# A change to a kernel

A Trainium2 kernel in raw Bass. Each change is traced through the code before it is run; then its result is given, and at the end why.

## The inputs

The reference program's inputs, by name, type and shape:

~~~text
x: float32 [1250, 512]
src: int32 [20000]
dst: int32 [20000]
edge_attr_8: float32 [20000, 8]
edge_type_2: int32 [20000]
edge_weight: float32 [20000]
L0_gnn_weight: float32 [512, 512]
L0_gnn_bias: float32 [512]
L1_gnn_basis1: float32 [30, 512, 512]
L1_gnn_att1: float32 [2, 30]
L1_gnn_gate_w1: float32 [2, 512, 1]
L1_gnn_root1: float32 [512, 512]
L1_gnn_bias1: float32 [512]
L1_gnn_basis2: float32 [30, 512, 512]
L1_gnn_att2: float32 [2, 30]
L1_gnn_gate_w2: float32 [2, 512, 1]
L1_gnn_root2: float32 [512, 512]
L1_gnn_bias2: float32 [512]
L2_gnn_W: float32 [512, 512]
L2_gnn_b: float32 [512]
L3_gnn_Wq: float32 [512, 512]
L3_gnn_bq: float32 [512]
L3_gnn_Wk: float32 [512, 512]
L3_gnn_bk: float32 [512]
L3_gnn_Wv: float32 [512, 512]
L3_gnn_bv: float32 [512]
L3_gnn_Wo: float32 [512, 512]
L3_gnn_bo: float32 [512]
~~~

## The kernel

This version passes the check below. Parts that the changes do not touch are left out, as marked.

~~~python
from contextlib import ExitStack
import concourse.bass as bass
from concourse import mybir
F32 = mybir.dt.float32
F16 = mybir.dt.float16
BF16 = mybir.dt.bfloat16
I32 = mybir.dt.int32
ALU = mybir.AluOpType
ACT = mybir.ActivationFunctionType
AX = mybir.AxisListType
P = 128
NODES = 1250
NT = -(-NODES // P)
NN = NT * P
D = 512
FT = D // P
EDGES = 20000
EC = 125
CH = EDGES // EC
HALF = CH // 2
HEADS = 8
DK = D // HEADS
BASES = 30
BJ = BASES * FT
RELS = 2
EPS = 1e-5
CW = 32
TT = NN // CW
MA = 4
MH = CW * MA
# ... lines 31 to 36 left out
RB = 256
# ... lines 38 to 49 left out
ZF = 40
ZS = 2
ZE = 14
ZB = 16
def gnn_resnorm(nc, a, out):
    ctx = ExitStack()
    with ctx:
        def sb(name, shape, dt):
            return ctx.enter_context(nc.sbuf_tensor(name, shape, dt))
        def sem(name):
            return ctx.enter_context(nc.semaphore(name))
        def dram(name, shape, dt):
            return nc.dram_tensor(name, shape, dt, kind="Internal").ap()
        bias_d = dram("bias_d", (DUMP + GC * P, HEADS), F32)
        w_d = [dram(f"w_d{i}", (RELS * FT, P, 2, D), F16) for i in range(2)]
        tab_d = dram("tab_d", (1, TT), I32)
        key_d = dram("key_d", (1, EDGES), F32)
        max_d = dram("max_d", (QUADS, NT * 4, P), F16)
        XX = sb("XX", [P, NT * D + FT * NN], F32)
        X = XX[:, 0:NT * D].rearrange("p (k f) -> p k f", k=NT)
        XT = XX[:, NT * D:].rearrange("p (f n) -> p f n", f=FT)
        R1 = sb("R1", [P, 2 * NT * NN], F16)
        R2 = sb("R2", [P, NT * NN], F32)
        R3 = sb("R3", [P, RELS * FT * NN], F32)
        W = sb("W", [P, 3, FT, D], F32)
        ident = sb("ident", [P, P], F32)
        ident16 = sb("ident16", [P, P], F16)
        ones = sb("ones", [P, P], F32)
        ones16 = sb("ones16", [P, P], F16)
        b16 = sb("b16", [P, 2, D], F16)
        attbd = sb("attbd", [P, 2, RELS, FT], F32)
        stat = sb("stat", [P, 16], F32)
        gw16 = sb("gw16", [P, 2, 2, FT, RELS], F16)
        gate = sb("gate", [P, NT, RELS], F32)
        qkb = sb("qkb", [DK, 2, HEADS], F32)
        w_b = W[:, :, :, :].rearrange("p a b c -> p (a b c)")
        r1 = R1[:, :]
        r1f = R1[:, :].bitcast(F32)
        r2 = R2[:, :]
# ... lines 89 to 95 stand in the diff
        assert HOTS * NN // 2 + 4 * NN <= RELS * FT * NN
        o = 0
        def in_w(n):
            nonlocal o
            o += n
            assert o <= 3 * FT * D
            return w_b[:, o - n:o]
        ah = [in_w(NN) for b in range(2)]
        al = [in_w(NN // 2).bitcast(F16) for b in range(2)]
        key = in_w(CH)
        base = in_w(TT).rearrange("p (t u) -> p t u", u=4)
        iota16 = in_w(NN // 2).bitcast(F16)
        tab = in_w(TT)[0:1, :].bitcast(I32)
        assert o >= 2 * FT * D
        zero = in_w(NN)
        more = zero.bitcast(F16).rearrange("p (s r) -> p s r", s=MORE)
        o = 0
        def tmp(n):
            nonlocal o
            o += n
            assert o <= NT * NN
            return r1f[:, o - n:o]
        src_i = tmp(CH).bitcast(I32)
        dst_i = tmp(CH).bitcast(I32)
        typ_i = tmp(CH).bitcast(I32)
        wgt = tmp(CH)
        dcm_i = tmp(2 * EC).bitcast(I32).rearrange("p (g e) -> p g e", g=2)
        dcm = tmp(2 * EC).rearrange("p (g e) -> p g e", g=2)
        ext = tmp(4)
        diag4 = tmp(4 * HALF).rearrange("p (q c) -> p q c", q=4)
        crow = tmp(4 * HALF)
        ramp = tmp(CH)
        inside = tmp(CH)
        cond = tmp(CH)
        val = tmp(CH)
        bound = tmp(2)
        lohi = tmp(2)
        tabi = tmp(3).bitcast(I32)
        upper = tmp(TT)
        attin = tmp(2 * RELS)
        jmask = tmp(FT)
        jp = tmp(2)
        jpi = tmp(2).bitcast(I32)
        visits = tmp(1)
        rowf = tmp(CH)
        parts_i = tmp(CH).bitcast(I32)
        parts = tmp(CH)
        part_col = tmp(CH)
        over = tmp(CH)
# ... lines 145 to 155 stand in the diff
        SUP = r3[:, 0:NT * D].bitcast(F16).rearrange("p (q k f) -> p q k f", q=2, k=NT)
        Z = r3.bitcast(F16).rearrange("p (r q k f) -> p r q k f", r=RELS, q=2, k=NT)
        basis = [region[:, at:at + 8 * D].rearrange("p (s t n) -> p s t n", s=2, t=4)
                 for region, at in ((r3, NT * D), (r2, 8 * D))]
        wst = [region[:, at:at + 4 * D].bitcast(F16).rearrange("p (g h q n) -> p g h q n", g=2, q=2, h=2)
               for region, at in ((w_b, 0), (r2, 16 * D))]
        def whole(at):
            return r2[:, at:at + FT * D].rearrange("p (f n) -> p f n", f=FT)
        SPLITS = [(whole(0), 2), (whole(2 * FT * D), 2), (whole(3 * FT * D), 0), (whole(4 * FT * D), 1),
                  (whole(0), 2), (whole(FT * D), 0)]
        o = 5 * FT * D
        HT = r2[:, o:o + D]
        o += D
        bhl = r2[:, o:o + BC * HEADS].bitcast(F16).rearrange("p (c m) -> p c m", c=BC)
        o += BC * HEADS
        bramp = r2[:, o:o + GC * EC // 2].bitcast(F16)
        BM = r2[:, 0:GC * BC * EC // 2].bitcast(F16).rearrange("p (c e) -> p c e", c=BC)
        BMW = r2[:, GC * BC * EC // 2:GC * BC * EC].bitcast(F16).rearrange("p (c e) -> p c e", c=BC)
        BK = r2[:, FT * D:FT * D + 2 * BC * EC].rearrange("p (s n) -> p s n", s=2)
        o = FT * D
        def tmp2(n):
            nonlocal o
            o += n
            assert o <= 2 * FT * D
            return r2[:, o - n:o]
        bsrc_c = tmp2(2 * EC).bitcast(I32).rearrange("p (g e) -> p g e", g=2)
        bdst_c = tmp2(2 * EC).bitcast(I32).rearrange("p (g e) -> p g e", g=2)
        bsrc_t = tmp2(CH).bitcast(I32)
        bdst_t = tmp2(CH).bitcast(I32)
        bsf = tmp2(2 * EC).rearrange("p (g e) -> p g e", g=2)
        bdf = tmp2(2 * EC).rearrange("p (g e) -> p g e", g=2)
        btf = tmp2(CH)
        o = 2 * HEADS * NN // 2 + NN // 2 + RB
        def kept(n):
            nonlocal o
            o += n
            assert o <= NT * NN
            return r2[:, o - n:o]
        attr = kept(CH * HEADS).rearrange("p (c h) -> p c h", h=HEADS)
# ... lines 195 to 212 left out
        def halves(region, slot, n):
            return region[0:n, slot * HEADS * NN // 2:(slot + 1) * HEADS * NN // 2].bitcast(F16).rearrange(
                "p (h n) -> p h n", h=HEADS)
        QHH = halves(r2, 0, P)
        QL = halves(r2, 1, DK + 1)
        KHL = halves(r3, 0, P)
# ... lines 219 to 224 left out
        mxT = r1f[:, o1 + 160:o1 + 160 + P].bitcast(F16).rearrange("p (q n) -> p q n", q=QUADS)
# ... lines 226 to 233 left out
        junk = r2[:, o2:o2 + NN // 2].bitcast(F16)
        negative = r2[0:DK, o2 + NN // 2 + P:o2 + NN // 2 + P + DK // 2].bitcast(F16)
# ... lines 236 to 242 left out
        PS = ctx.enter_context(nc.psum_tensor("PS", [P, 8, 512], F32))
# ... lines 244 to 256 left out
        own_made = sem("own_made")
# ... lines 258 to 260 left out
        built = sem("built")
        evicted = sem("evicted")
        stored = [sem(f"stored{j}") for j in range(4)]
        a_built = sem("a_built")
# ... lines 265 to 267 left out
        x_pad = sem("x_pad")
# ... lines 269 to 358 left out
        def tile_ranges(eng, t4):
            ap = tab[:, bass.ds(t4 * 4, 4)]
# ... lines 361 to 390 left out
        def TURNED(i):
            return PS[:, 2 * (i % 3):2 * (i % 3) + 2, :].rearrange("p a b -> p (a b)").bitcast(F16)
# ... lines 393 to 401 left out
        def _(sp):
# ... lines 403 to 405 left out
            sp.dma_start(typ_i, a["type_t"]).then_inc(edges_in, 16)
            sp.dma_start(wgt, a["weight_t"]).then_inc(edges_in, 16)
            for i in range(2):
                sp.dma_start(attin[0:BJ, RELS * i:RELS * (i + 1)], a[f"att{i + 1}_r"]).then_inc(edges_in, 16)
                sp.dma_start(gw[:, i, :, :], a[f"gate_w{i + 1}_t"].rearrange("p (t r) -> p t r", r=RELS)).then_inc(
                    edges_in, 16)
            sp.dma_start(qkb[:, 0, :], a["bq_t"]).then_inc(edges_in, 16)
            sp.dma_start(qkb[:, 1, :], a["bk_t"]).then_inc(edges_in, 16)
            sp.wait_ge(brow_zero, 1)
            for n, name in enumerate(BIASES):
                sp.dma_start(brow[32 * (n % 4):32 * (n % 4) + 2, n // 4, :],
                             a[name].rearrange("(u n) -> u n", u=1).broadcast_to([2, D])).then_inc(edges_in, 16)
            sp.wait_ge(tab_out, 1)
            sp.dma_start(tab_d[0, :].rearrange("(t k) -> t k", k=1), tabi[0:TT, 0:1]).then_inc(tab_out, 16)
            sp.wait_ge(tab_out, 17)
            sp.dma_start(tab, tab_d).then_inc(tab_in, 16)
            for t in range(TT):
                k, j = divmod(t, 4)
                if j == 0 and k >= 2:
                    sp.wait_ge(a0_made, k - 1)
                sp.wait_ge(evicted, t + 3)
                for r in range(RELS):
                    sp.dma_start(CT[32 * j:32 * j + 32, r, k, :], stage16[32 * r:32 * r + 32, j, 0:NN]).then_inc(
                        stored[j], 16)
                sp.dma_start(al[k % 2][32 * j:32 * j + 32, :], stage16[64:96, j, 0:NN]).then_inc(stored[j], 16)
                sp.dma_start(ah[k % 2][32 * j:32 * j + 32, :], stage[96:128, j, :]).then_inc(stored[j], 16)
            def load_basis(m):
                layer, s = divmod(m, MIXES)
                sp.dma_start(basis[layer][:, m % 2, :, :].rearrange("p c n -> p (c n)"),
                             a[f"basis{layer + 1}_s"][s]).then_inc(basis_in[m % 2], 16)
            def mixed(m):
                if m % MIXES < MIXES - 2:
                    sp.wait_ge(w_done, m + 1)
                    load_basis(m + 2)
            def weights_in(layer):
                for r in range(RELS):
                    for q in range(2):
                        sp.dma_start(W16[:, r, q, :, :],
                                     w_d[layer][FT * r:FT * (r + 1), :, q, :].rearrange("j p n -> p j n")).then_inc(
# ... lines 445 to 451 stand in the diff
            sp.wait_ge(zero_out, 16 * ZS)
            sp.dma_start(W0.rearrange("p t n -> p (t n)"), a["W0"]).then_inc(w0_in, 16)
            sp.wait_ge(x_pad, 1)
            sp.dma_start(X[0:LAST, NT - 1, :], a["x"][(NT - 1) * P:NODES, :]).then_inc(x_in[3], 16)
            for j in range(4):
                sp.wait_ge(stored[j], 64 * (NT + 1))
            for m in range(2):
                load_basis(m)
            for m in range(MIXES):
                mixed(m)
            sp.wait_ge(a0_made, NT)
            sp.wait_ge(w_stored, 64 * MIXES // 2)
            weights_in(0)
            sp.wait_ge(o_done, NT)
            load_whole(0, "root1")
            sp.dma_start(bdst_c[0:HALF, :, :], a["dst_c"].rearrange("(g c) e -> c g e", g=2)).then_inc(b_in, 16)
            sp.dma_start(bsrc_c[0:HALF, :, :], a["src_c"].rearrange("(g c) e -> c g e", g=2)).then_inc(b_in, 16)
            sp.dma_start(bdst_t, a["dst_t"]).then_inc(b_in, 16)
            sp.dma_start(bsrc_t, a["src_t"]).then_inc(b_in, 16)
            sp.dma_start(attr, a["attr_t"]).then_inc(b_in, 16)
            for m in range(2):
                load_basis(MIXES + m)
            sp.wait_ge(keyc_made, 1)
            sp.dma_start(key_d[0, :].rearrange("(g c e) -> c g e", g=2, e=EC), bdf[0:HALF, :, :]).then_inc(key_out, 16)
            sp.wait_ge(key_out, 16)
            sp.wait_ge(bkey_made, 1)
            def load_keys(b):
                sp.dma_start(BK[:, b % 2, :],
                             key_d[:, b * BC * EC:(b + 1) * BC * EC].broadcast_to([P, BC * EC])).then_inc(
                                 k_in[b % 2], 16)
            for b in range(2):
                load_keys(b)
            for i in range(NT):
                sp.wait_ge(bm_made, i + 1)
                load_keys(i + 2)
                if i < 8:
                    for m in range(4):
                        mixed(MIXES + 4 * i + m)
            sp.wait_ge(w_stored, 64 * MIXES)
# ... lines 491 to 535 left out
                sp.wait_ge(x_made, 3 * NT + i + 1)
                sp.dma_start(out[i * P:i * P + n, :], X[0:n, i, :]).then_inc(out_sem, 16)
            sp.wait_ge(out_sem, 16 * NT)
        @block.gpsimd
        def _(pool):
            pool.memset(brow, 0.0).then_inc(brow_zero, 1)
            pool.iota(iota16, [[1, NN]], base=0, channel_multiplier=0,
                      allow_small_or_imprecise_dtypes=True).then_inc(const, 1)
            pool.iota(pidx[:, :], [[0, 1]], base=0, channel_multiplier=1,
                      allow_small_or_imprecise_dtypes=True).then_inc(const, 1)
            pool.iota(jpi[:, 0:1], [[0, 1]], base=0, channel_multiplier=1).then_inc(const, 1)
            pool.memset(ident[:, :], 0.0).then_inc(const, 1)
            pool.memset(ident16[:, :], 0.0).then_inc(const, 1)
            pool.memset(upper[:, :], 1.0).then_inc(const, 1)
            pool.memset(ones[:, :], 1.0).then_inc(const, 1)
            pool.memset(ones16[:, :], 1.0).then_inc(const, 1)
            pool.memset(eps, EPS).then_inc(const, 1)
            pool.wait_ge(const, 9)
            for m in (ident, ident16):
                pool.affine_select(out=m[:, :], in_=m[:, :], compare_op=ALU.not_equal, fill=1.0,
                                   base=0, pattern=[[-1, P]], channel_multiplier=1).then_inc(const, 1)
            pool.affine_select(out=upper, in_=upper, compare_op=ALU.is_ge, fill=0.0,
                               base=0, pattern=[[1, TT]], channel_multiplier=-1).then_inc(const, 1)
            pool.memset(zero, 0.0).then_inc(zero_made, 1)
            pool.wait_ge(zero_made, 1)
            def zeros(n):
                cells = bias_d[0:DUMP, :].rearrange("(n p s) h -> n p (s h)", n=ZF, p=P)
                if n < ZS:
                    pool.dma_start(cells[n].rearrange("p (a b) -> p a b", b=NN),
                                   zero.rearrange("p (u n) -> p u n", u=1).broadcast_to([P, 2, NN])).then_inc(
                                       zero_out, 16)
                else:
                    pool.dma_start(cells[n], cells[0]).then_inc(zero_out, 16)
            for n in range(ZS):
                zeros(n)
            pool.wait_ge(zero_out, 16 * ZS)
            for n in range(ZS, ZE):
                zeros(n)
            for k in range(NT):
# ... lines 575 to 581 stand in the diff
            for n in range(ZE + ZB, ZF):
                zeros(n)
            pool.iota(bramp, [[-1, GC * EC]], base=GC * EC, channel_multiplier=0,
                      allow_small_or_imprecise_dtypes=True).then_inc(bramp_made, 1)
            pool.wait_ge(zero_out, 16 * ZF)
            for b in range(BATCHES):
                if b == BATCHES - 1:
                    pool.wait_ge(loops_out, NT)
                    pool.memset(KH[DK:DK + 1, :, :], MSCALE).then_inc(kone_made, 1)
                pool.wait_ge(bsl_made, b + 1)
                for c in range(b * BC, (b + 1) * BC):
                    if c and c % GC == 0:
                        pool.wait_ge(scattered, 16 * c)
                    pool.indirect_dma_start(bias_d, bass.IndirectOffsetOnAxis(ap=idx[0:EC, c:c + 1], axis=0),
                                            attr[0:EC, c, :], None, bounds_check=DUMP + GC * P - 1, oob_is_err=True,
                                            compute_op=ALU.add).then_inc(scattered, 16)
        CONST = 12
        EDGE_LOADS = 11 + len(BIASES)
        @block.vector
        def _(dve):
            V = nc.vector
            chain = [0]
            def step(ins):
                chain[0] += 1
                ins.then_inc(vs, 1)
                dve.wait_ge(vs, chain[0])
            dve.sem_inc(more_made, CH)
            dve.wait_ge(const, CONST)
            dve.wait_ge(edges_in, 16 * EDGE_LOADS)
            step(V.tensor_copy(dcm[0:HALF, :, :], dcm_i[0:HALF, :, :]))
            V.tensor_reduce(ext[0:HALF, 0:2], dcm[0:HALF, :, :], AX.X, ALU.min)
            step(V.tensor_reduce(ext[0:HALF, 2:4], dcm[0:HALF, :, :], AX.X, ALU.max))
            for q in range(4):
                ins = V.tensor_scalar(diag4[0:HALF, q, :], ident[0:HALF, 0:HALF], ext[0:HALF, q:q + 1], None, ALU.mult)
            ins.then_inc(ready, 1)
            step(V.tensor_scalar(flat(base[0:EC, :, :]), iota16[0:EC, 0:TT], float(NN), None, ALU.mult))
            V.tensor_scalar(bound[0:TT, 0:1], pidx[0:TT, :], float(CW), None, ALU.mult)
            step(V.tensor_scalar(bound[0:TT, 1:2], pidx[0:TT, :], float(CW), float(CW - 1), ALU.mult, ALU.add))
            step(V.tensor_scalar(ramp[0:TT, :], iota16[0:TT, 0:CH], -1.0, float(CH), ALU.mult, ALU.add))
            dve.wait_ge(ext_t, 1)
            step(V.tensor_copy(crow[0:TT, :], mm_out(0, 4 * HALF, TT)))
            step(V.tensor_scalar(inside[0:TT, :], crow[0:TT, 0:CH], bound[0:TT, 1:2], None, ALU.is_le))
            step(V.scalar_tensor_tensor(cond[0:TT, :], crow[0:TT, CH:2 * CH], bound[0:TT, 0:1], inside[0:TT, :],
                                        ALU.is_ge, ALU.mult))
            step(V.tensor_tensor(val[0:TT, :], cond[0:TT, :], ramp[0:TT, :], ALU.mult))
            step(V.tensor_reduce(lohi[0:TT, 0:1], val[0:TT, :], AX.X, ALU.max))
            step(V.tensor_scalar(lohi[0:TT, 0:1], lohi[0:TT, 0:1], -1.0, float(CH), ALU.mult, ALU.add))
            step(V.tensor_scalar(lohi[0:TT, 0:1], lohi[0:TT, 0:1], float(CH - FIXED - 1), None, ALU.min))
            step(V.tensor_scalar(ramp[0:TT, :], iota16[0:TT, 0:CH], 1.0, None, ALU.add))
            step(V.tensor_tensor(val[0:TT, :], cond[0:TT, :], ramp[0:TT, :], ALU.mult))
            step(V.tensor_reduce(lohi[0:TT, 1:2], val[0:TT, :], AX.X, ALU.max))
            step(V.scalar_tensor_tensor(lohi[0:TT, 1:2], lohi[0:TT, 0:1], float(FIXED + 1), lohi[0:TT, 1:2], ALU.add, ALU.max))
            V.scalar_tensor_tensor(visits[0:TT, :], lohi[0:TT, 1:2], -float(FIXED), lohi[0:TT, 0:1], ALU.add,
                                   ALU.subtract).then_inc(ready, 1)
            step(V.tensor_copy(rowf[0:EC, :], src_i[0:EC, :]))
            dve.wait_ge(ext_t, 2)
            step(V.tensor_tensor(bound[0:TT, 0:1], PS[0:TT, 3, 0:1], lohi[0:TT, 1:2], ALU.subtract))
            step(V.tensor_scalar(bound[0:TT, 0:1], bound[0:TT, 0:1], float(CH), None, ALU.add))
            V.tensor_copy(tabi[0:TT, 0:1], bound[0:TT, 0:1])
            V.tensor_copy(tabi[0:TT, 1:2], lohi[0:TT, 0:1])
            step(V.tensor_copy(tabi[0:TT, 2:3], visits[0:TT, :]))
            for k in range(2):
                step(V.tensor_scalar(tabi[0:TT, 0:1], tabi[0:TT, 0:1], 8, None, ALU.logical_shift_left))
                step(V.tensor_tensor(tabi[0:TT, 0:1], tabi[0:TT, 0:1], tabi[0:TT, k + 1:k + 2], ALU.bitwise_or))
            V.tensor_copy(inside[0:TT, 0:1], visits[0:TT, :]).then_inc(tab_out, 1)
            step(V.tensor_copy(part_col[0:EC, :], dst_i[0:EC, :]))
            step(V.tensor_scalar(parts_i[0:EC, :], part_col[0:EC, :], 1.0 / CW, None, ALU.mult))
            step(V.tensor_copy(parts[0:EC, :], parts_i[0:EC, :]))
            step(V.scalar_tensor_tensor(part_col[0:EC, :], parts[0:EC, :], -float(CW), part_col[0:EC, :], ALU.mult,
                                        ALU.add))
            for test, by in ((ALU.is_lt, -1.0), (ALU.is_ge, 1.0)):
                edge = 0.0 if by < 0 else float(CW)
                step(V.tensor_scalar(over[0:EC, :], part_col[0:EC, :], edge, by, test, ALU.mult))
                step(V.tensor_tensor(parts[0:EC, :], parts[0:EC, :], over[0:EC, :], ALU.add))
# ... lines 656 to 675 stand in the diff
            step(V.tensor_copy(jp[:, 0:1], jpi[:, 1:2]))
            step(V.tensor_scalar(jmask, iota16[:, 0:FT], jp[:, 0:1], None, ALU.is_equal))
            for i in range(2 * RELS):
                V.tensor_scalar(attbd[0:BJ, i // RELS, i % RELS, :], jmask[0:BJ, :], attin[0:BJ, i:i + 1],
                                None, ALU.mult)
            step(V.tensor_reduce(lowrow, ident[:, :].rearrange("p (g u) -> p g u", u=32)[:, :, 1], AX.X, ALU.add))
            step(V.tensor_scalar(lowrow, lowrow, -1.0, None, ALU.mult))
            step(V.tensor_copy(b16[:, :, :], brow))
            V.scalar_tensor_tensor(b16[:, :, :], b16[:, :, :], lowrow, brow, ALU.mult, ALU.add).then_inc(b16_made, 1)
            dve.wait_ge(zero_out, 16 * ZS)
            dve.wait_ge(own_made, 1)
            dve.wait_ge(b16_made, 1)
            dve.wait_ge(tab_in, 16)
            def make(rng, t4, j):
                lo, hi, off = rng
                def fixed(m):
                    V.tensor_scalar(hot[0:EC, FIXED * (j % 2) + m, :], iota16[0:EC, :], base[0:EC, bass.ds(t4, 1), j],
                                    key[0:EC, bass.ds(lo + m, 1)], ALU.add, ALU.is_equal).then_inc(hot_made, 1)
                dve.wait_ge(built, t4 * 4 + (j + 1))
                fixed(0)
                with dve.Fori(lo + FIXED, hi) as c:
                    v = c + off
                    dve.wait_ge(more_used, v + 1)
                    V.tensor_scalar(flat(more[0:EC, bass.ds(v & (MORE - 1), 1), :]), iota16[0:EC, :],
                                    base[0:EC, bass.ds(t4, 1), j], key[0:EC, bass.ds(c, 1)], ALU.add,
                                    ALU.is_equal).then_inc(more_made, 1)
                for m in range(1, FIXED):
                    fixed(m)
            def asum(k, b):
                for j in range(4):
                    dve.wait_ge(stored[j], (k + 2) * 64)
                V.tensor_tensor(ah[b], ah[b], al[b], ALU.add).then_inc(asum_made, 1)
            def a0_low(k, b):
                dve.wait_ge(a0h_made, k + 1)
                V.tensor_tensor(flat(A16[:, 1, bass.ds(k, 1), :]), ah[b], flat(A16[:, 0, bass.ds(k, 1), :]),
                                ALU.subtract).then_inc(a0_made, 1)
            def windows(t4, lag, b):
                rngs = tile_ranges(dve, t4)
                make(rngs[0], t4, 0)
# ... lines 715 to 729 left out
            V.tensor_tensor(A16[:, 1, NT - 2, :], ah[0], A16[:, 0, NT - 2, :], ALU.subtract).then_inc(a0_made, 1)
# ... lines 731 to 734 left out
            V.tensor_tensor(A16[:, 1, NT - 1, :], ah[1], A16[:, 0, NT - 1, :], ALU.subtract).then_inc(a0_made, 1)
            def turned_low(n, i):
                dve.wait_ge(xth_made, (n - 1) * NT + i + 1)
                V.tensor_tensor(XT16[:, 1, :, i * P:(i + 1) * P],
                                PS[:, 6 + i % 2, :].rearrange("p (a b) -> p a b", a=FT),
                                XT16[:, 0, :, i * P:(i + 1) * P], ALU.subtract).then_inc(xt_made, 1)
            def mixed_low(m):
                layer, h = m // MIXES, m % 2
                dve.wait_ge(wh_made, m + 1)
                V.tensor_tensor(wst[layer][:, m // 2 % 2, h, 1, :], mm_out(MIXED(m), D), wst[layer][:, m // 2 % 2, h, 0, :],
                                ALU.subtract).then_inc(wl_made, 1)
            def split_low(n):
                src, slot = SPLITS[n]
                dve.wait_ge(w16h_made, n + 1)
                V.tensor_tensor(W16[:, slot, 1, :, :], src, W16[:, slot, 0, :, :], ALU.subtract).then_inc(w16_made, 1)
            def norm(s, i):
# ... lines 751 to 753 left out
                if s == 3:
                    V.scalar_tensor_tensor(x, z, dis[:, i:i + 1], x, ALU.mult, ALU.add).then_inc(o_used, 1)
# ... lines 756 to 762 left out
                V.tensor_scalar(x, x, mv[:, 0:1], rstd, ALU.subtract, ALU.mult).then_inc(x_made, 1)
                dve.wait_ge(x_made, NORMS[s] * NT + i + 1)
            def z_low(s, k):
                for r in range(ZRELS[s]):
# ... lines 767 to 769 left out
                    V.scalar_tensor_tensor(Z[:, r, 1, k, :], mm_out(zi % 2, D), scale, Z[:, r, 0, k, :], ALU.mult,
                                           ALU.subtract).then_inc(zl_made, 1)
            dve.wait_ge(evicted, TT + 2)
            V.memset(PS[:, 2, :], 0.0)
            V.memset(PS[:, 5, :], 0.0).then_inc(ps_zero, 1)
            for i in range(NT + 2):
                if i >= 2:
                    dve.wait_ge(suph_made, i - 1)
                    V.tensor_tensor(SUP[:, 1, i - 2, :], mm_out(i % 2, D), SUP[:, 0, i - 2, :],
                                    ALU.subtract).then_inc(sup_made, 1)
# ... lines 780 to 789 left out
            for k in range(1, NT):
                z_low(1, k)
                if k == 2:
# ... lines 793 to 795 left out
                    V.scalar_tensor_tensor(bdf[0:HALF, :, :], bdf[0:HALF, :, :], float(NN), bsf[0:HALF, :, :],
                                           ALU.mult, ALU.add).then_inc(keyc_made, 1)
                    V.tensor_copy(bkey[0:EC, :], bdst_t[0:EC, :])
                    step(V.tensor_copy(btf[0:EC, :], bsrc_t[0:EC, :]))
                    V.scalar_tensor_tensor(bkey[0:EC, :], bkey[0:EC, :], float(NN), btf[0:EC, :],
                                           ALU.mult, ALU.add).then_inc(bkey_made, 1)
                if k == 3:
                    V.tensor_reduce(bmax[0:EC, :], attr[0:EC, :, :].rearrange("p c h -> p h c"), AX.X,
                                    ALU.max).then_inc(bmax_made, 1)
                    for e in range(GC):
                        V.tensor_scalar(own_ramp[:, e:e + 1], pidx, -1.0, float((GC - e) * EC), ALU.mult, ALU.add)
                    for e in range(GC):
                        V.tensor_scalar(own_dump[:, e:e + 1], pidx, float(DUMP + e * P), None, ALU.add)
                if k == 5:
# ... lines 810 to 812 left out
                    V.tensor_scalar(diag8[0:HEADS, :], ident[0:HEADS, 0:HEADS], bmax1[0:HEADS, :], None,
                                    ALU.mult).then_inc(bdiag_made, 1)
                if k == 7:
                    dve.wait_ge(bmb_done, 1)
                    V.tensor_tensor(attr[0:EC, :, :], attr[0:EC, :, :],
                                    PS[0:EC, 6, 0:HEADS].rearrange("p (u h) -> p u h", u=1).broadcast_to(
                                        [EC, CH, HEADS]), ALU.subtract).then_inc(bdiff_made, 1)
            def matched(b, lows=()):
# ... lines 821 to 829 left out
                V.tensor_tensor(BM[0:EC, :, :].rearrange("p (g i) e -> p g i e", i=GC),
                                BK[0:EC, b % 2, :].rearrange("p (g u e) -> p g u e", u=1, e=GC * EC).broadcast_to(four),
                                bkey[0:EC, cs].rearrange("p (g i u) -> p g i u", i=GC, u=1).broadcast_to(four),
                                ALU.is_equal).then_inc(bm_made, 1)
                dve.wait_ge(bm_made, b + 1)
                low()
                step(V.tensor_tensor(BMW[0:EC, :, :], BM[0:EC, :, :],
                                     bramp[0:EC, :].rearrange("p (u e) -> p u e", u=1).broadcast_to(
                                         [EC, BC, GC * EC]), ALU.mult))
# ... lines 839 to 841 left out
                step(V.tensor_scalar(bhl[0:EC, :, 0:HEADS], attr[0:EC, cs, :], BSCALE, None, ALU.mult))
                V.scalar_tensor_tensor(bhl[0:EC, :, HEADS:], attr[0:EC, cs, :], BSCALE, bhl[0:EC, :, 0:HEADS],
                                       ALU.mult, ALU.subtract).then_inc(bhl_made, 1)
                V.tensor_tensor(notrep[0:EC, :].rearrange("p (g i) -> p g i", i=GC),
                                first[0:EC, :].rearrange("p (g i) -> p g i", i=GC),
                                own_ramp[0:EC, :].rearrange("p (u i) -> p u i", u=1).broadcast_to([EC, BC // GC, GC]),
                                ALU.not_equal)
                step(V.tensor_tensor(moved[0:EC, :].rearrange("p (g i) -> p g i", i=GC),
                                     own_dump[0:EC, :].rearrange("p (u i) -> p u i", u=1).broadcast_to(
                                         [EC, BC // GC, GC]),
                                     bkey[0:EC, cs].rearrange("p (g i) -> p g i", i=GC), ALU.subtract))
                step(V.tensor_tensor(moved[0:EC, :], moved[0:EC, :], notrep[0:EC, :], ALU.mult))
# ... lines 854 to 901 left out
            V.tensor_scalar(negative, ident16[0:DK, 0:DK], -1.0, None, ALU.mult).then_inc(negative_made, 1)
            for i in range(NT):
                norm(3, i)
                blk = CT[:, 0, i, i * P:(i + 1) * P]
                V.tensor_tensor(blk, blk, ident16[:, :], ALU.subtract).then_inc(loops_out, 1)
# ... lines 907 to 912 left out
            def neighbours(i):
                dve.wait_ge(mt_done, i + 1)
                V.tensor_scalar(nmask[:, i, 0:NODES], TURNED(i)[:, 0:NODES], 0.0, -BIG, ALU.is_equal, ALU.mult).then_inc(
# ... lines 916 to 925 left out
            def max_kept(q):
                mxf = mx[:, q, :, :].rearrange("p a b -> p (a b)")
                V.scalar_tensor_tensor(mxk[:, q, :], mxf, -BIG / 10, mxf, ALU.is_gt, ALU.mult).then_inc(mxk_made, 1)
            def max_turned(q):
                dve.wait_ge(mxt_done, q + 1)
                V.tensor_scalar(mxT[0:NT * 4, q, :], mm_out(BANK_OF("m", q), P, NT * 4), -1.0 / MSCALE, None, ALU.mult).then_inc(
# ... lines 932 to 944 left out
            def weigh(n):
# ... lines 946 to 950 left out
                V.scalar_tensor_tensor(p, p, BIG,
                                       BR[t % NB].rearrange("p (r h) -> p h r", h=HEADS)[:, 4 * q:4 * q + 4, 0:w],
                                       ALU.min, ALU.mult).then_inc(p_made, 1)
# ... lines 954 to 964 left out
            def divided(rb, q):
# ... lines 966 to 970 left out
                V.tensor_tensor(y, y, rden[:, q, 0:w].rearrange("p (u r) -> p u r", u=1).broadcast_to([P, 2, w]),
                                ALU.mult).then_inc(y_made, 1)
# ... lines 973 to 978 left out
            def normalised(k, lo, hi):
                dve.wait_ge(std4_made, k + 1)
                step(V.reciprocal(rstds[:, lo:hi], rstds[:, lo:hi]))
                for i in range(lo, hi):
                    V.tensor_scalar(X[:, i, :], X[:, i, :], mvs[:, i, 0:1], rstds[:, i:i + 1], ALU.subtract,
                                    ALU.mult).then_inc(x_made, 1)
# ... lines 985 to 1006 left out
        def _(act):
            S = nc.scalar
# ... lines 1009 to 1012 left out
            def a0_high(k, b):
                act.wait_ge(asum_made, k + 1)
                S.activation(flat(A16[:, 0, bass.ds(k, 1), :]), ah[b], ACT.Copy).then_inc(a0h_made, 1)
            def group(t4, b=None):
                for j in range(4):
                    act.wait_ge(built, t4 * 4 + (j + 3))
# ... lines 1019 to 1164 left out
            def high_part(g):
# ... lines 1166 to 1168 left out
                for e in range(2):
                    h = 2 * o_ + e
                    ins = S.activation((QHH, KHL)[which][0:DK, h, lo:hi],
                                       PS[DK * e:DK * (e + 1), BANK_OF("q", g), 0:hi - lo],
                                       ACT.Identity, bias=qkb[:, which, h:h + 1])
                ins.then_inc(qkh_made, 1)
            def low_part(g):
# ... lines 1176 to 1178 left out
                for e in range(2):
                    h = 2 * o_ + e
                    low = KHL[DK:P, h, lo:hi] if which else QL[0:DK, h, lo:hi]
                    ins = S.activation(low, PS[DK * e:DK * (e + 1), BANK_OF("q", g), 0:hi - lo], ACT.Identity,
                                       bias=qkb[:, which, h:h + 1])
                ins.then_inc(qkl_made, 1)
# ... lines 1185 to 1206 left out
            act.wait_ge(s_used, NT * HEADS)
            def y_kept(rb, q):
                n = rb * QUADS + q
                act.wait_ge(pv_done, QUADS * NT * rb + QUADS * (NT - 1) + q + 1)
                w = width(rb)
                S.activation(yT[:, 2 * q:2 * q + 2, rb * RB:rb * RB + w],
                             PS[:, 4 + q, :].rearrange("p (e r) -> p e r", e=2)[:, :, 0:w], ACT.Copy).then_inc(y_read, 1)
            for n in range(STEPS):
                rb, m = divmod(n, QUADS * NT)
                act.wait_ge(st_done, n + 1)
                if n >= 4:
                    act.wait_ge(pv_done, n - 3)
                w = width(rb)
                S.activation(ER[:, n % 4, :].rearrange("p (h r) -> p h r", h=4)[:, :, 0:w],
                             PS[:, 2 * (n % 2):2 * (n % 2) + 2, :].rearrange("p a (e r) -> p (a e) r", e=2)[:, :, 0:w],
                             ACT.Exp, scale=DK ** -0.5).then_inc(e_made, 1)
                if rb and m in (0, 1):
                    y_kept(rb - 1, m)
            for q in range(QUADS):
                y_kept(NRB - 1, q)
            def deviations(k, lo, hi):
                act.wait_ge(stats_made, hi)
                S.activation(rstds[:, lo:hi], mvs[:, lo:hi, 1], ACT.Sqrt, bias=eps).then_inc(std4_made, 1)
            deviations(0, 0, 2 * (NRB - 1))
            deviations(1, 2 * (NRB - 1), NT)
        @block.tensor
        def _(pe):
            T = nc.tensor
            pe.wait_ge(const, CONST)
            pe.wait_ge(ready, 1)
            T.matmul(mm_out(0, 4 * HALF, TT), ones[0:HALF, 0:TT], diag4[0:HALF, :, :].rearrange("p a b -> p (a b)"),
                     start=True, stop=True).then_inc(ext_t, 1)
            pe.wait_ge(ready, 2)
            T.matmul(mm_out(3, 1, TT), upper[0:TT, :], visits[0:TT, :], start=True, stop=True).then_inc(ext_t, 1)
            pe.sem_inc(more_used, CH + MORE)
            pe.sem_inc(built, 2)
            pe.wait_ge(tab_in, 16)
            def build(rng, j, t4):
                lo, hi, off = rng
# ... lines 1246 to 1252 stand in the diff
                    pe.wait_ge(hot_made, t4 * 16 + (FIXED * j + m + 1))
                    return visit(lo + m, lambda p0, p1: hot[0:EC, FIXED * (j % 2) + m, p0:p1], m == 0)
                pe.wait_ge(evicted, t4 * 4 + (j + 1))
                fixed(0)
                with pe.Fori(lo + FIXED, hi) as c:
                    v = c + off
                    pe.wait_ge(more_made, v + 1)
                    visit(c, lambda p0, p1: flat(more[0:EC, bass.ds(v & (MORE - 1), 1), p0:p1]),
                          False).then_inc(more_used, 1)
                for m in range(1, FIXED):
                    ins = fixed(m)
                ins.then_inc(built, 1)
            pe.wait_ge(own_made, 1)
            with pe.Fori(0, NT) as t4:
                rngs = tile_ranges(pe, t4)
                for j in range(4):
                    build(rngs[j], j, t4)
            pe.sem_inc(a_built, 1)
            def mix(m):
                layer = m // MIXES
                pe.wait_ge(basis_in[m % 2], 16 * (m // 2 + 1))
                if m >= 2:
                    pe.wait_ge(wl_made, m - 1)
                for c in range(4):
                    ins = T.matmul(PS[32 * c:32 * c + RELS * FT, MIXED(m), :],
                                   attbd[0:BJ, layer, :, :].rearrange("p r j -> p (r j)"),
                                   basis[layer][0:BJ, m % 2, c, :], start=True, stop=True, skip_group_check=True)
                ins.then_inc(w_done, 1)
            def turn(n, i):
                if n == 0:
                    pe.wait_ge(x_in[i // 3], 16)
                elif n == 2:
                    pe.wait_ge(h_made, i + 1)
                else:
                    pe.wait_ge(x_made, {1: 0, 3: 1, 4: 2}[n] * NT + i + 1)
                if n * NT + i >= 2:
                    pe.wait_ge(xt_made, n * NT + i - 1)
                for f in range(FT):
                    src = HT[:, f * P:(f + 1) * P] if n == 2 else X[:, i, f * P:(f + 1) * P]
                    ins = T.transpose(PS[:, 6 + i % 2, f * P:(f + 1) * P], src, ident[:, :])
                ins.then_inc(xt_done, 1)
            def gates(layer, i):
# ... lines 1295 to 1299 left out
                for n, (p, q) in enumerate(THREE):
                    for f in range(FT):
                        ins = T.matmul(PS[:, 3, RELS * i:RELS * (i + 1)], XT16[:, p, f, i * P:(i + 1) * P],
                                       gw16[:, q, layer, f, :], start=n == 0 and f == 0, stop=n == 2 and f == FT - 1)
                ins.then_inc(gate_done, 1)
            def z_tile(s, k):
                pe.wait_ge(xt_made, s * NT + k + 1)
                for r in range(ZRELS[s]):
# ... lines 1308 to 1315 left out
                    for n, (lhs, rhs) in enumerate(terms):
                        ins = T.matmul(mm_out(zi % 2, D), lhs, rhs, start=n == 0, stop=n == len(terms) - 1)
                    ins.then_inc(zz_done, 1)
            def out_tile(s, i, mixes=()):
# ... lines 1320 to 1338 left out
                for n, (lhs, rhs) in enumerate(terms):
                    ins = T.matmul(mm_out(4 + i % 2, D), lhs, rhs, start=n == 0, stop=n == len(terms) - 1)
                    if mixes and n % every == every - 1 and n < len(terms) - 1:
                        mix(mixes.pop(0))
                ins.then_inc(o_done, 1)
            pe.wait_ge(evicted, TT + 2)
            pe.wait_ge(ps_zero, 1)
            pe.wait_ge(b16_made, 1)
            for i in range(NT + 2):
                if i < NT:
                    turn(0, i)
                if i >= 2:
# ... lines 1351 to 1356 left out
                    for f in range(FT):
                        ins = T.matmul(mm_out(i % 2, D), XT[:, f, rows], W0[:, f, :], start=f == 0, stop=f == FT - 1)
                    ins.then_inc(sup_done, 1)
# ... lines 1360 to 1387 left out
            def summed(b):
# ... lines 1389 to 1391 left out
                for c in range(BC):
                    for i in range(GC):
                        ins = T.matmul(PS[0:EC, 0, 16 * c:16 * c + 16],
                                       BM[0:EC, c // GC * GC + i, c % GC * EC:(c % GC + 1) * EC],
                                       bhl[0:EC, c // GC * GC + i, :], start=i == 0, stop=i == GC - 1)
                ins.then_inc(bsum_done, 1)
# ... lines 1398 to 1417 left out
            def degrees(i):
                pe.wait_ge(csum_made, i + 1)
                for k in range(NT):
                    ins = T.matmul(PS[:, 3, 32 + i:33 + i], CT[:, 0, k, i * P:(i + 1) * P], ones16[:, 0:1],
                                   start=k == 0, stop=k == NT - 1)
                ins.then_inc(deg_done, 1)
# ... lines 1424 to 1463 left out
            def queries_keys(g):
# ... lines 1465 to 1467 left out
                for n, (p, q) in enumerate(THREE):
                    for f in range(FT):
                        ins = T.matmul(mm_out(BANK_OF("q", g), hi - lo), W16[:, 1 + which, q, f, o_ * P:(o_ + 1) * P],
                                       XT16[:, p, f, lo:hi], start=n == 0 and f == 0, stop=n == 2 and f == FT - 1)
                ins.then_inc(q_done, 1)
            def less_high(g):
# ... lines 1474 to 1476 left out
                for e in range(2):
                    ins = T.matmul(PS[DK * e:DK * (e + 1), BANK_OF("q", g), 0:hi - lo], negative,
                                   (QHH, KHL)[which][0:DK, 2 * o_ + e, lo:hi], start=False, stop=True,
                                   skip_group_check=True)
                ins.then_inc(ql_done, 1)
# ... lines 1482 to 1490 left out
            def neighbours(i):
                if i >= 3:
                    pe.wait_ge(nmask_made, i - 2)
                for k in range(NT):
                    ins = T.transpose(TURNED(i)[:, k * P:(k + 1) * P], CT[:, 0, k, i * P:(i + 1) * P], ident16[:, :])
                ins.then_inc(mt_done, 1)
            def max_scores(idx):
# ... lines 1498 to 1500 left out
                for b, (lo, hi) in enumerate(REAL):
                    ins = T.matmul(mm_out(3 * (idx % 2) + b, hi - lo), QHH[:, h, i * P:(i + 1) * P],
                                   KHL[:, h, lo:hi], start=True, stop=True)
                ins.then_inc(s_done, 1)
# ... lines 1505 to 1547 left out
            def scores(n):
# ... lines 1549 to 1556 left out
                for i in range(4):
                    h = 4 * q + i
                    for k, (key, query) in enumerate(((KHL, QHH), (KH, QL))):
                        ins = T.matmul(PS[:, 2 * (n % 2) + i // 2, (i % 2) * RB:(i % 2) * RB + w],
                                       key[:, h, j * P:(j + 1) * P], query[:, h, cols], start=k == 0, stop=k == 1)
                ins.then_inc(st_done, 1)
            def weighted(n):
# ... lines 1564 to 1576 left out
                for i in range(4):
                    ins = T.matmul(PS[32 * i:32 * i + 32, 6, q * RB:q * RB + w], ones[:, 0:32],
                                   ER[:, n % 4, i * RB:i * RB + w],
                                   start=j == 0 and q == 0, stop=j == NT - 1, skip_group_check=True)
                ins.then_inc(pv_done, 1)
# ... lines 1582 to 1648 left out
~~~

## The check

Each version is built for the chip and then run in the instruction-level simulator with its race detector on. The run must end, and the outputs must be finite and agree with the reference within bounds. A version can fail by a data race, a semaphore race, a deadlock, NaN or inf, wrong values, a read of memory that it has not written, or a refusal by the build. The simulator fills memory that was never written with NaN and refuses most reads of bytes that still belong to an earlier tile. The race detector takes semaphore waits and drains, with what follows from them, as order. Queue order serves between TensorE's matmuls and transposes, except in the row-tile case below; on another engine it does not order a compute instruction's write after an earlier compute instruction's read, whatever the distance. It also counts as data races, when nothing orders them, two engines on one PSUM bank and 32-partition quadrant, reads included; two matmuls from different row tiles of one tiling mode into one bank and quadrant; and two Pool instructions in which different Q7 cores both read or both write the same 16 partitions, the cores being counted from each operand's start partition. A wait on an engine's compute instruction covers its earlier compute instructions. Most reads of SBUF or PSUM bytes last written under another tensor's name are refused, padding included.

## Change 1, to the kernel above

~~~diff
--- before.py
+++ after.py
@@ -89,7 +89,7 @@
         r3 = R3[:, :]
         CT = R1[:, :].rearrange("p (r k n) -> p r k n", r=2, k=NT)
         A16 = r2.bitcast(F16).rearrange("p (q k n) -> p q k n", q=2, k=NT)
-        own = XX[:, :].bitcast(F16).rearrange("p (c m w) -> p c m w", c=CH, m=MA)
+        own = XX[:, :].bitcast(F16).rearrange("p (m w c) -> p m w c", c=CH, m=MA)
         hot = r3[:, 0:HOTS * NN // 2].bitcast(F16).rearrange("p (s r) -> p s r", s=HOTS)
         stage = r3[:, HOTS * NN // 2:HOTS * NN // 2 + 4 * NN].rearrange("p (s r) -> p s r", s=4)
         stage16 = stage.bitcast(F16)
@@ -145,11 +145,12 @@
         gw = tmp(2 * FT * RELS).rearrange("p (i f r) -> p i f r", i=2, f=FT)
         lowrow = tmp(1)
         o = 0
-        eq = r2[:, o:o + CH * CW // 2].bitcast(F16).rearrange("p (c w) -> p c w", c=CH)
+        eq = r2[:, o:o + CH * CW // 2].bitcast(F16).rearrange("p (w c) -> p w c", c=CH)
         o += CH * CW // 2
-        valA = r2[:, o:o + CH * MA // 2].bitcast(F16).rearrange("p (c m) -> p c m", m=MA)
+        valA = r2[:, o:o + CH * MA // 2].bitcast(F16).rearrange("p (m c) -> p m c", m=MA)
         o += CH * MA // 2
         brow = r2[:, o:o + 2 * D].rearrange("p (a n) -> p a n", a=2)
+        part16 = r2[:, o + 2 * D:o + 2 * D + CH // 2].bitcast(F16)
         XT16 = XX[:, NT * D:].bitcast(F16).rearrange("p (q f n) -> p q f n", q=2, f=FT)
         W16 = w_b.bitcast(F16).rearrange("p (s q f n) -> p s q f n", s=3, q=2, f=FT)
         W0 = W[:, 2, :, :]
@@ -445,7 +446,7 @@
                                          w_in[layer], 16)
             def load_whole(n, name):
                 sp.dma_start(SPLITS[n][0].rearrange("p t n -> p (t n)"), a[name]).then_inc(late_in[n], 16)
-            sp.wait_ge(a_built, 1)
+            sp.wait_ge(built, TT + 2)
             for k in range(0, NT - 1, 3):
                 sp.dma_start(X[:, k:k + 3, :], a["x"][k * P:(k + 3) * P, :].rearrange("(k p) f -> p k f", p=P)).then_inc(
                     x_in[k // 3], 16)
@@ -575,7 +576,7 @@
                 pool.wait_ge(built, 4 * k + 3)
                 for n in range(ZE + ZB * k // NT, ZE + ZB * (k + 1) // NT):
                     zeros(n)
-            pool.wait_ge(a_built, 1)
+            pool.wait_ge(built, TT + 2)
             pool.memset(X[:, NT - 1, :], 0.0).then_inc(x_pad, 1)
             pool.wait_ge(o_done, NT)
             pool.wait_ge(w_in[0], 16 * 4)
@@ -656,20 +657,19 @@
                 step(V.scalar_tensor_tensor(part_col[0:EC, :], over[0:EC, :], -float(CW), part_col[0:EC, :], ALU.mult,
                                             ALU.add))
             step(V.scalar_tensor_tensor(key[0:EC, :], parts[0:EC, :], float(NN), rowf[0:EC, :], ALU.mult, ALU.add))
-            V.tensor_scalar(valA[0:EC, :, 0], typ_i[0:EC, :], 0, None, ALU.is_equal)
-            V.tensor_scalar(valA[0:EC, :, 1], typ_i[0:EC, :], 0, None, ALU.not_equal)
-            step(V.tensor_copy(valA[0:EC, :, 3], wgt[0:EC, :]))
-            step(V.tensor_tensor(valA[0:EC, :, 2], wgt[0:EC, :], valA[0:EC, :, 3], ALU.subtract))
-            step(V.tensor_tensor(eq[0:EC, :, :],
-                                 part_col[0:EC, :].rearrange("p (c u) -> p c u", u=1).broadcast_to([EC, CH, CW]),
-                                 iota16[0:EC, 0:CW].rearrange("p (u w) -> p u w", u=1).broadcast_to([EC, CH, CW]),
-                                 ALU.is_equal))
+            V.tensor_scalar(valA[0:EC, 0, :], typ_i[0:EC, :], 0, None, ALU.is_equal)
+            V.tensor_scalar(valA[0:EC, 1, :], typ_i[0:EC, :], 0, None, ALU.not_equal)
+            step(V.tensor_copy(valA[0:EC, 3, :], wgt[0:EC, :]))
+            step(V.tensor_tensor(valA[0:EC, 2, :], wgt[0:EC, :], valA[0:EC, 3, :], ALU.subtract))
+            step(V.tensor_copy(part16[0:EC, :], part_col[0:EC, :]))
+            for w in range(CW):
+                ins = V.tensor_scalar(eq[0:EC, w, :], part16[0:EC, :], float(w), None, ALU.is_equal)
+            step(ins)
             V.tensor_copy(rowf[0:EC, 0:1], rowf[0:EC, 0:1]).then_inc(ready, 1)
-            V.tensor_tensor(own[0:EC, 0:CH, :, :],
-                            eq[0:EC, 0:CH, :].rearrange("p c (u w) -> p c u w", u=1).broadcast_to(
-                                [EC, CH, MA, CW]),
-                            valA[0:EC, 0:CH, :].rearrange("p c (m u) -> p c m u", u=1).broadcast_to(
-                                [EC, CH, MA, CW]), ALU.mult).then_inc(own_made, 1)
+            V.tensor_tensor(own[0:EC, :, :, :],
+                            eq[0:EC, :, :].rearrange("p (u w) c -> p u w c", u=1).broadcast_to([EC, MA, CW, CH]),
+                            valA[0:EC, :, :].rearrange("p m (u c) -> p m u c", u=1).broadcast_to([EC, MA, CW, CH]),
+                            ALU.mult).then_inc(own_made, 1)
             step(V.tensor_copy(gw16[:, 0, :, :, :], gw))
             V.tensor_tensor(gw16[:, 1, :, :, :], gw, gw16[:, 0, :, :, :], ALU.subtract)
             step(V.tensor_scalar(jpi[:, 1:2], jpi[:, 0:1], FT - 1, None, ALU.bitwise_and))
@@ -1246,7 +1246,7 @@
                 def visit(c, hots, first):
                     for b, (p0, p1) in enumerate(PIECES):
                         ins = T.matmul(mm_out(3 * (j % 2) + b, p1 - p0),
-                                       own[0:EC, bass.ds(c, 1), :, :].rearrange("p c m w -> p (c m w)"),
+                                       own[0:EC, :, :, bass.ds(c, 1)].rearrange("p m w c -> p (m w c)"),
                                        hots(p0, p1), start=first, stop=True, skip_group_check=True)
                     return ins
                 def fixed(m):
~~~

### Trace

1. Hunks, in order.
- `own` (all of XX, fp16): order `(c m w)` becomes `(m w c)`.
- `eq` and `valA` (in r2): `(w c)` and `(m c)`. New `part16` in r2 after `brow`.
- SP, before the X loads: `a_built >= 1` becomes `built >= TT + 2`.
- Pool, before the X pad memset: the same substitution.
- DVE: `valA` indexed by row; `part16` copy; 32 `tensor_scalar` writes of `eq`; `own` product over [EC, MA, CW, CH].
- PE `visit`: stationary operand is `own[0:EC, :, :, ds(c,1)]`.

2. Do the shapes close? CH = 160, MA = 4, CW = 32, NT = 10, NN = 1280, TT = 40. XX holds 5120 + 5120 = 10240 fp32 words, or 20480 fp16. With c = 160 and m = 4, w = 20480/640 = 32. `eq` has 5120 fp16 and c = 160, so w = 32. `valA` has 640 fp16 and m = 4, so c = 160. All three agree.

3. Does `part16` collide with a neighbour? `eq` is words 0..2560 of r2, `valA` 2560..2880, `brow` 2880..3904, `part16` 3904..3984. It has 80 words, or 160 fp16, one per c, and R2 has 12800 words. Pool's `memset(brow)` and SP's bias loads end at 3904.

4. The same bytes later belong to A16. Half q=0 of tile k covers words 640k..640k+640, so `part16` lies in k = 6. ACT writes it in `a0_high` behind `act.wait_ge(asum_made, k + 1)`. DVE raises `asum_made` on an instruction issued after `step(ins)` on the `eq` loop, and that step already waited for the last read of `part16`. `eq` and `valA` are read by the product; DVE runs `dve.wait_ge(own_made, 1)` before `make` and before any `asum`. The order holds for all three. Omitted lines might place another early buffer at 3904, but none printed does.

5. DVE dependencies, first to last. `valA` rows 0 and 1 are written with no wait, then `step(V.tensor_copy(valA[0:EC, 3, :], ...))` waits on a later instruction, which covers them. Row 2 reads row 3 after that step. The `part16` copy reads `part_col`, whose last write is stepped. The loop for w = 0, 15 and 31 writes disjoint rows `eq[:, w, :]`, each 320 bytes, and reads only `part16`, which is complete. `step(ins)` marks w = 31 and covers the other 31. The `own` product then reads finished `eq` and `valA`. No same-engine read-after-write is left bare.

6. Is the value right? After correction `part_col` is the integer remainder in 0..31, exact in fp16. Comparing with `float(w)` gives the same 0/1 as comparison with `iota16[0:CW]`. The padding question does not arise: 160 × 125 = 20000 edges fill it. Then `own[m,w,c] = eq[w,c] * valA[m,c]`. The first operand repeats over m through `u=1` before w, the second over w through `u` between m and c. This is the former product, element for element.

7. Operand legality. The product has three free dims at most: output contiguous, `eq` steps 0,160,1, `valA` steps 160,0,1. The former form also had three. Everything is fp16 in SBUF on the same start partition 0, so no quadrant mismatch exists. The `tensor_scalar` has one fp16 tensor and an immediate. A 2-port mode could engage for it, but input and output do not overlap.

8. PE stationary operand. For column c, steps are m: 5120, w: 160, c: 1 with count 1. As 5120 = 32 × 160, m and w form one step-160 run of 128. The start is 2c bytes into the row: c = 0, 1 and 159 give 0, 2 and 318, all multiples of the fp16 size, which is all that the Trainium skill's SBUF page on operand start alignment asks. The furthest element is 127·160 + 159 = 20479, inside XX. Does the group `(m w c)` with a trailing count-1 dim flatten? Its step 1 does not chain with 160 except as a unit dim; the printed lines do not show the builder's handling, and a unit dim moves no address. Kept as the residual risk. Step 160 is also within the range for fast weight load, -1023 to 1024.

9. Output rows. The flattened order is still m·32 + w, so rows 0..31 remain m = 0 and rows 96..127 m = 3. SP's `stage16[32 * r:32 * r + 32...]`, `[64:96]` and `[96:128]` therefore still take the same kinds of value. Only c, the choice of chunk, moved out of the way. PSUM banks 3·(j%2)+b are unaltered.

10. Semaphore count. `pe.sem_inc(built, 2)` starts it at 2; each of 10 × 4 builds adds 1 through `ins.then_inc(built, 1)`. After tile 0 it is 6, after tile 5 it is 26, and at the end 42 = TT + 2. So the new waits are reachable, and only after the last build. ACT's `group` at t4 = 9, j = 3 waits for 36 + 6 = 42 too, which confirms the total. PE alone increments it in the printed lines.

11. Does 42 protect XX? The last increment sits on the final matmul of the last build. The Trainium skill's PSUM page says an engine-attached update fires on instruction completion, while a sequencer operation only follows dispatch. Matmuls complete in program order, so 42 covers every read of `own`. The removed `a_built` wait rested on a standalone `sem_inc`; nothing it ordered is lost, because earlier PE waits precede the last matmul as well. SP's X loads and Pool's memset of X[:, 9, :] both follow 42.

12. Deadlock? PE reaches 42 through `evicted`, `hot_made` and `more_made`. At SP the wait comes after its 40-trip store loop, so stage buffers are already drained into CT. Pool waits for 39 at k = 9, then 42. Neither the final PE build nor the ACT evictions need SP's X load or the pad memset. No cycle forms.

13. Weighing. No race, value error or unwritten read follows from the printed lines. The riskiest new access is the stride-160 stationary read of `own`, written under the same name and released by `pe.wait_ge(own_made, 1)`; its reuse is closed by `built >= 42`. The remaining doubt is the builder's flattening of the unit dim. The forecast is a pass.

Verdict before the run: it passes the check (chance of passing: 86 in 100).

### Result

The version passed the check. It also gave the right result on a Trainium2 chip.

## Why change 1 passed

A near version failed with a data race:

~~~text
RaceCondition: Single-core race (core 0)
WRITE(XX) without proper synchronization with prior op READ(XX) which is PE instruction #602, but this WRITE is only synchronized with PE instructions through #584.
Prior Instruction I-6505 :  PE Matmult out=[dt.float32@PS_set+2560:[[4096, 128], [1, 256]]] in=[dt.float16@R3_set+6144:[[20480, 125], [1, 256]], dt.float16@XX_set:R[PE_tmp_6501][[20480, 125], [160, 128]]] start_tensor_calc=True stop_tensor_calc=True tile_size=(128, 128) tile_position=(0, 0) 
Current Instruction I-692 :  PL Memset wait:S[a_built]>=1 out=[dt.float32@XX_set+4608:[[10240, 128], [1, 512]]] mode=Const constant=0  update:S[x_pad]++1
~~~

From that version to this one:

~~~diff
--- before.py
+++ after.py
@@ -447,5 +447,5 @@
             def load_whole(n, name):
                 sp.dma_start(SPLITS[n][0].rearrange("p t n -> p (t n)"), a[name]).then_inc(late_in[n], 16)
-            sp.wait_ge(a_built, 1)
+            sp.wait_ge(built, TT + 2)
             for k in range(0, NT - 1, 3):
                 sp.dma_start(X[:, k:k + 3, :], a["x"][k * P:(k + 3) * P, :].rearrange("(k p) f -> p k f", p=P)).then_inc(
@@ -577,5 +577,5 @@
                 for n in range(ZE + ZB * k // NT, ZE + ZB * (k + 1) // NT):
                     zeros(n)
-            pool.wait_ge(a_built, 1)
+            pool.wait_ge(built, TT + 2)
             pool.memset(X[:, NT - 1, :], 0.0).then_inc(x_pad, 1)
             pool.wait_ge(o_done, NT)
~~~

The risky place is the reuse of XX. `own` and X share it. In the new order one `visit` reads column c at step 160 for 128 elements, so every chunk's matmul spans the whole row. Words 4608 to 5119, which Pool's `pool.memset(X[:, NT - 1, :], 0.0)` clears, are read by the last matmuls too.

The near version kept `a_built`, raised by the standalone `pe.sem_inc(a_built, 1)`. The Trainium skill's PSUM page states that such a sequencer operation follows dispatch, not completion. The message agrees: the memset with `wait:S[a_built]>=1` is ordered only through PE #584, while #602 reads XX with `[160, 128]`.

This version waits for `built >= TT + 2`. The count is 2 + 40 = 42, and the last increment, `ins.then_inc(built, 1)`, sits on the final matmul, so all reads of `own` are complete. The SP loads of X get the same wait.

The passing kernel also used `a_built`. There chunk c held only words 64c to 64c+63, so the memset met chunks 72 to 79 and all of X chunks 0 to 79. The last tiles likely read only later chunks, with the earlier reads already covered by other waits. That rests on the edge order, which is not printed.

The trace in hindsight. The forecast was right, and step 11 decided it: it names the attached increment against the standalone one. Step 10's count of 42 recounts correctly.

Step 12 is false in "so stage buffers are already drained into CT": SP has only issued those stores there, and `sp.wait_ge(stored[j], 64 * (NT + 1))` comes after the X loads. The conclusion stands, since neither the final PE build nor the ACT evictions need SP's X load or the pad memset.

Step 8's doubt about the unit dim is settled by the build and the message's `[160, 128]`. Step 4 left open an unprinted buffer beside `part16`; the simulator and chip results show no harm from one.

To carry over. When a re-layout makes each read of a buffer stride across all of it, recheck every later reuse of those bytes. A release by a standalone `sem_inc` after the matmuls, with no wait that covers them and no drain between, does not prove they completed, whereas an increment attached to the last matmul does.
